# A change to a kernel

A Trainium2 kernel in raw Bass. Each change is traced through the code before it is run; then its result is given, and at the end why.

## The inputs

From the reference program:

~~~python
kernel_name = 'mk_gnn_resnorm_d4_gnn_r32_0b03c5'
~~~

The reference program's inputs, by name, type and shape:

~~~text
x: float32 [3125, 16]
src: int32 [100000]
dst: int32 [100000]
edge_attr_16: float32 [100000, 16]
edge_attr_2: float32 [100000, 2]
edge_attr_3: float32 [100000, 3]
edge_attr_48: float32 [100000, 48]
L1_gnn_fc0_w1: float32 [48, 48]
L1_gnn_fc0_b1: float32 [48]
L1_gnn_fc0_w2: float32 [48, 320]
L1_gnn_fc0_b2: float32 [320]
L1_gnn_fc1_w1: float32 [48, 48]
L1_gnn_fc1_b1: float32 [48]
L1_gnn_fc1_w2: float32 [48, 320]
L1_gnn_fc1_b2: float32 [320]
L1_gnn_bn0_gs: float32 [16]
L1_gnn_bn0_bs: float32 [16]
L1_gnn_bn0_gv: float32 [4]
L1_gnn_bn1_gs: float32 [16]
L1_gnn_bn1_bs: float32 [16]
L2_gnn_W_enet: float32 [2, 256]
L2_gnn_b_enet: float32 [256]
L2_gnn_W_root: float32 [16, 16]
L2_gnn_bias: float32 [16]
L2_gnn_gamma: float32 [16]
L2_gnn_beta: float32 [16]
L3_gnn_W1: float32 [16, 16]
L3_gnn_b1: float32 [16]
L3_gnn_W2: float32 [16, 16]
L3_gnn_b2: float32 [16]
~~~

## The kernel

This version passes the check below. Parts that the changes do not touch are left out, as marked.

~~~python
from contextlib import ExitStack
import concourse.bass as bass
from concourse import mybir
ALU = mybir.AluOpType
ACT = mybir.ActivationFunctionType
AX = mybir.AxisListType
F32 = mybir.dt.float32
BF16 = mybir.dt.bfloat16
F16 = mybir.dt.float16
I32 = mybir.dt.int32
F32R = mybir.dt.float32r
RMAX = bass.bass_isa.ReduceOp.max
# ... lines 13 to 19 left out
SUP = T * P
NSUP = 98
EP = NSUP * SUP
PAIRS = NSUP // 2
# ... lines 24 to 45 left out
QUADS = PAIRS // 2
# ... lines 47 to 54 left out
assert PAIRS % 2 == 1 and NSUP % 2 == 0 and NSUP % R == 2 and EP >= E and NP_ > N
# ... lines 56 to 60 left out
def build(nc, a):
    with ExitStack() as ctx:
        def sb(name, shape, dt=F32):
            return ctx.enter_context(nc.sbuf_tensor(name, shape, dt))
        def sem(name):
            return ctx.enter_context(nc.semaphore(name))
# ... lines 67 to 89 left out
        src_v = sb("src_v", [P, NSUP, T])
        src_n = sb("src_n", [P, NSUP, T])
        rhat = sb("rhat", [P, NSUP, T, 3])
        rn = sb("rn", [P, NSUP, T])
# ... lines 94 to 97 left out
        rsq = xtf[:, 0:NSUP * T * 3]
# ... lines 99 to 110 left out
        blk = sb("blk", [P, 2, NSUP])
# ... lines 112 to 114 left out
        blk2 = sb("blk2", [P, 2, PAIRS])
        win2 = sb("win2", [P, PAIRS], I32)
        win = sb("win", [P, NSUP], I32)
        neg_dst = rn
# ... lines 119 to 122 left out
        ht = sb("ht", [P, 2, SUP])
# ... lines 124 to 139 left out
        w2 = [sb(f"w2_{l}", [P, 2, MJ * D]) for l in range(2)]
        par = sb("par", [P, 9, D])
        GS0, BS0, GV0, GS1, BS1, B2, GA, BE, C1 = range(9)
        c2 = sb("c2", [P, D])
        wst = sb("wst", [P, 2 * D])
        gw1 = sb("gw1", [P, P])
        gw2 = sb("gw2", [P, P])
        x = sb("x", [P, NB, D])
        acc = sb("acc", [P, NB, 64])
        accf = acc[0:NSUP, :, :].rearrange("p q f -> p (q f)")
        row_i = accf[:, 0:SUP].bitcast(I32)
        row_v = accf[:, SUP:SUP + SUP // 2].bitcast(F16)
        row_f = xtf[0:NSUP, 0:SUP]
        row_h = xtf[0:NSUP, SUP:2 * SUP]
        t1 = sb("t1", [P, NB, 32])
        t2 = sb("t2", [P, NB, 32])
        r1 = sb("r1", [P, NB])
        rcd = sb("rcd", [P, NB])
        rcs = sb("rcs", [P, NB])
        dinv = sb("dinv", [P, NB])
        tab = sb("tab", [P, NB, 32])
        hh = sb("hh", [P, NB, D])
        stat = sb("stat", [P, 32])
        sm = sb("sm", [P, 32])
        sv = sb("sv", [P, 32])
        r1_root = sb("r1_root", [P, NB])
        r1_t = sb("r1_t", [P, NB])
        sv_root = sb("sv_root", [P, SW])
        sv_t = sb("sv_t", [P, SW])
        rn_root = xtf[:, 0:NSUP * T]
        rn_t = xtf[:, NSUP * T:2 * NSUP * T]
        ps = ctx.enter_context(nc.psum_tensor("ps", [P, 8, 512], F32))
        psf = ps[:, :, :].rearrange("p b n -> p (b n)")
        TBANK = [0, 1, 2, 3, 4, 6, 7]
        nm_banks = [0, 4, 5]
        s_par = sem("s_par")
# ... lines 176 to 181 stand in the diff
        s_x = sem("s_x")
        s_iota = sem("s_iota")
        s_dve = sem("s_dve")
        s_ext = sem("s_ext")
        s_extp = sem("s_extp")
        s_setup = sem("s_setup")
        s_node = sem("s_node")
        s_tab = sem("s_tab")
        s_tabr = sem("s_tabr")
        s_str = sem("s_str")
        s_sts = sem("s_sts")
        s_nmi = sem("s_nmi")
        s_nmt = sem("s_nmt")
        s_nmc = sem("s_nmc")
        s_nmo = sem("s_nmo")
        s_accd = sem("s_accd")
        s_step = sem("s_step")
        s_th = sem("s_th")
        s_sqi = sem("s_sqi")
        s_sqo = sem("s_sqo")
        s_thi = sem("s_thi")
        s_row = sem("s_row")
        s_rowv = sem("s_rowv")
        s_vtab = sem("s_vtab")
        s_fin = sem("s_fin")
        s_out = sem("s_out")
        oh_ready = [[sem(f"oh_ready{p}_{h}") for h in range(2)] for p in range(2)]
        dl_done = sem("dl_done")
        oh_used = [[sem(f"oh_used{p}_{h}") for h in range(2)] for p in range(2)]
        of_abs = {p: sem(f"of_abs{p}") for p in (3, 4)}
        of_ready = {p: sem(f"of_ready{p}") for p in (3, 4)}
        of_used = {p: sem(f"of_used{p}") for p in (3, 4)}
        od_ready = {p: sem(f"od_ready{p}") for p in (3, 4)}
        row_used = [sem(f"row_used{p}") for p in range(2)]
        ea_in = [sem(f"ea_in{r}") for r in range(R)]
        ea_hi = sem("ea_hi")
# ... lines 218 to 249 left out
        tabs = [nc.dram_tensor(f"table{p}", (P * TROW, w), F32, kind="Internal").ap()
# ... lines 251 to 262 left out
        def load_window(eng, s, table=None):
            word = eng.value_load((win if table is None else table)[0:1, bass.ds(s, 1)], min_val=0, max_val=(1 << 23) - 1)
# ... lines 265 to 269 left out
        def _(sp):
# ... lines 271 to 278 left out
            sp.dma_start(rhat[:, :, :, :].rearrange("p s t c -> p s (t c)"), e3).then_inc(s_idx0, 16)
# ... lines 280 to 284 left out
            for h in range(2):
                load_pair(1, 2 + h)
                part = slice(h * PAIRS, (h + 1) * PAIRS)
                sp.dma_start(ea2[:, part, :, :].rearrange("p s t c -> p s (t c)"), e2[:, part, :]).then_inc(s_idx0, 16)
# ... lines 289 to 303 left out
            with sp.Fori(3, PAIRS // R) as i:
                for r in range(R):
                    load_pair(i, r)
            load_pair(PAIRS // R, 0)
# ... lines 308 to 316 left out
            for p in range(2):
                for b in range(2):
# ... lines 319 to 323 left out
                    if p == 1:
                        for h in range(2):
                            sp.wait_ge(gl_in[0][b][h], PAIRS * 16 * (T // 2))
# ... lines 327 to 331 left out
                with sp.Fori(1, PAIRS) as i:
# ... lines 333 to 347 left out
            for k in range(2):
                load_vb(2, k, 2 * k + 1)
                for h in range(2):
                    sp.wait_ge(gl_in[1][k][h], PAIRS * 16 * (T // 2))
# ... lines 352 to 355 left out
                    refill(2, i, k)
            refill(2, QUADS, 0)
            def load_tail(p, b, s):
                n = TAIL[b]
                sp.dma_start(vb[:, b, 0:n * P], vtab[bass.ds(s, 1), SUP - n * P:SUP].broadcast_to([P, n * P]))\
                    .then_inc(vb_in[p][b], 16)
            for p in (3, 4):
                sp.wait_ge(oht_done[p - 1], (PAIRS if p == 3 else NSUP) * NC)
                for b in range(2):
                    load_tail(p, b, b)
                for r in range(R):
                    if p == 3 and r < 2:
                        sp.wait_ge(g_in[2][r], (QUADS + 1 - r) * 16 * T)
                    elif p == 4:
                        sp.wait_ge(g_in[3][r], (ROUNDS + (1 if r < 2 else 0)) * 16 * GPS[r % 2])
                    load_idx(p, r, r)
                store_table(p)
                def refill_ring(i, r, more):
                    s = i * R + r
                    sp.wait_ge(oht_done[p], s * NC + NC)
                    load_tail(p, r % 2, s + 2)
                    if more:
                        sp.wait_ge(g_in[p][r], (i + 1) * 16 * GPS[r % 2])
                        load_idx(p, r, s + R)
                with sp.Fori(0, ROUNDS - 1) as i:
                    for r in range(R):
                        refill_ring(i, r, True)
                for r in range(R):
                    refill_ring(ROUNDS - 1, r, r < 2)
            sp.wait_ge(s_fin, 1)
            full = N // P
            sp.dma_start(a["out"][0:full * P, :].rearrange("(q p) f -> p q f", p=P), x[:, 0:full, :]).then_inc(s_out, 16)
            sp.dma_start(a["out"][full * P:N, :], x[0:N - full * P, full, :]).then_inc(s_out, 16)
            sp.wait_ge(s_out, 32)
            sp.wait_ge(s_tab, 16 * 5)
        @block.gpsimd
# ... lines 392 to 397 stand in the diff
            def table_rows(ids, blocks, k):
                flat = ids[:, :, :].rearrange("p s t -> p (s t)")
                pool.wait_ge(s_blocks, k + 1)
                nc.gpsimd.tensor_scalar(blocks, blocks, -float(P * TROW - 1), None, ALU.mult).then_inc(s_rows, 1)
                nc.gpsimd.tensor_scalar(flat, flat, float(TROW), None, ALU.mult).then_inc(s_rows, 1)
                pool.wait_ge(s_rows, 3 * k + 2)
                nc.gpsimd.tensor_tensor(flat, flat, blocks, ALU.add).then_inc(s_rows, 1)
                pool.wait_ge(s_rows, 3 * k + 3)
            table_rows(dst_i, row_t[:, :], 0)
            pool.sem_inc(ea_lo, R)
            def rest_of(j, r):
                pool.wait_ge(ea_hi, j + 1)
                nc.gpsimd.tensor_tensor(ea16[:, r, :, :, :], ea16[:, r, :, :, :], vals[:, r, :, :, 0:D],
                                        ALU.subtract).then_inc(ea_rest, 1)
            def low_part(j, r):
                pool.wait_ge(ea_mid, j + 1)
                nc.gpsimd.tensor_tensor(vals[:, r, :, :, 2 * D + 1:3 * D + 1], ea16[:, r, :, :, :],
                                        vals[:, r, :, :, D + 1:2 * D + 1], ALU.subtract).then_inc(ea_lo, 1)
            rest_of(0, 0)
            with pool.Fori(0, PAIRS // R) as i:
                for r in range(R):
# ... lines 419 to 424 stand in the diff
                pool.sem_inc(s_step, 1)
                for t in range(T if p == 2 else GPS[b % 2]):
                    nc.gpsimd.indirect_dma_start(
                        out=(gb if p == 2 else gr)[:, b, t, 0:tabw[p]], out_offset=None, in_=tabs[p],
                        in_offset=bass.IndirectOffsetOnAxis(ap=idx[:, b, t:t + 1], axis=0)).then_inc(g_in[p][b], 16)
            def gather_half(p, b, seen, h):
                pool.sem_inc(s_step, 1)
                if h == 0:
                    pool.wait_ge(idx_in[p][b], seen * 16)
                    pool.sem_inc(s_step, 1)
                for t in range(h * (T // 2), (h + 1) * (T // 2)):
                    nc.gpsimd.indirect_dma_start(
                        out=gb[:, b, t, 0:tabw[p]], out_offset=None, in_=tabs[p],
                        in_offset=bass.IndirectOffsetOnAxis(ap=idx[:, b, t:t + 1], axis=0)).then_inc(gl_in[p][b][h], 16)
            for p in range(2):
                if p == 1:
                    table_rows(src_i, row_t[:, :], 1)
                pool.wait_ge(s_tab, 16 * (p + 1))
                for b in range(2):
                    for h in range(2):
                        gather_half(p, b, 1, h)
                with pool.Fori(1, PAIRS) as i:
                    for b in range(2):
                        for h in range(2):
                            pool.wait_ge(p_done[p], i * 8 + (4 * b + 2 * h - 6))
                            gather_half(p, b, i + 1, h)
            def gather_pair(i, k):
                pool.wait_ge(vp_done, (i * 2 + k) * 6 + 1)
                gather(2, k, i + 1)
            pool.wait_ge(s_tab, 16 * 3)
            with pool.Fori(0, QUADS) as i:
                for k in range(2):
                    gather_pair(i, k)
            gather_pair(QUADS, 0)
            for p in (3, 4):
                pool.wait_ge(s_tab, 16 * (p + 1))
# ... lines 461 to 469 left out
        def _(act):
            taken = [0]
            def root(out, in_):
                act.wait_ge(s_sqi, taken[0] + 1)
                nc.scalar.activation(out, in_, ACT.Sqrt).then_inc(s_sqo, 1)
                taken[0] += 1
            def node_root():
                root(r1_root[:, :], r1[:, :])
            def stat_root():
                root(sv_root[:, :], sv[:, 0:SW])
            def load_pair(r):
                for b in range(2):
                    nc.scalar.dma_start(ea16[:, r, b, :, :].rearrange("p t f -> p (t f)"), e16[2 * r + b, :, :]).then_inc(ea_in[r], 16)
            def high_part(j, r, seen):
                act.wait_ge(ea_in[r], seen * 32)
                act.wait_ge(row_used[0], j + 1)
                nc.scalar.activation(vals[:, r, :, :, 0:D], ea16[:, r, :, :, :], ACT.Copy).then_inc(ea_hi, 1)
            def mid_part(j, r):
                act.wait_ge(ea_rest, j + 1)
                nc.scalar.activation(vals[:, r, :, :, D + 1:2 * D + 1], ea16[:, r, :, :, :], ACT.Copy).then_inc(ea_mid, 1)
            def block_distance(j):
                lo, hi, off = load_window(act, j, win2)
                with act.Fori(lo, hi) as c:
                    c = nc.s_assert_within(c, 0, NB - 1, skip_runtime_bounds_check_because="a block index out of the window table")
                    turn = act.snap((off + c) & (R - 1), min_val=0, max_val=R - 1)
                    act.wait_ge(oh_ready[0][1], off + c + 1)
                    act.sem_inc(s_turn, 1)
                    nc.scalar.activation(dst_l[:, bass.ds(turn, 1), :, :].rearrange("p o h t -> p (o h t)"),
                                         dst_f[:, bass.ds(j * 2, 2), :].rearrange("p h t -> p (h t)"), ACT.Identity,
                                         bias=base_n[:, bass.ds(c, 1)]).then_inc(dl_done, 1)
            def feature_step(i, r, left):
                j = i * R + r
                block_distance(j)
                if left > 2:
                    high_part(j + 2, (r + 2) % R, i + 1 + (r + 2) // R)
                if left > 1:
                    mid_part(j + 1, (r + 1) % R)
            for r in range(R - 1):
                load_pair(r)
            high_part(0, 0, 1)
            high_part(1, 1, 1)
            mid_part(0, 0)
            act.wait_ge(s_setup, 1)
            act.sem_inc(dl_done, BIAS)
            with act.Fori(0, PAIRS // R - 1) as i:
                for r in range(R):
                    feature_step(i, r, R)
            for j in range(PAIRS - PAIRS % R - R, PAIRS):
# ... lines 518 to 524 stand in the diff
                    act.wait_ge(h_mm[l], s + 1)
                    nc.scalar.activation(ht[0:EH + EK + 1, b, 0:SUP // 2], ps[0:EH + EK + 1, 5, :], ACT.Relu,
                                         bias=b1[l][0:EH + EK + 1, 0:1]).then_inc(h_act[l], 1)
                def source_onehots(s, b, h):
                    t0, t1 = 4 * h, min(4 * h + 4, AT)
                    for t in range(t0, t1):
                        nc.scalar.activation(oh5[:, b, t, :], iota_f[:, 0:CW], ACT.Abs,
                                             bias=src_n[:, bass.ds(s, 1), t]).then_inc(a_abs[l], 1)
                    act.wait_ge(a_abs[l], s * AT + t1)
                    nc.scalar.activation(oh5[:, b, t0:t1, :], oh5[:, b, t0:t1, :].bitcast(F32),
                                         ACT.Relu, bias=ones[:, 0:1], scale=-1.0).then_inc(a_done[l], 1)
                def step(s, b, first, last):
                    if not first:
                        act.wait_ge(sc_mm[l], s * T - 4)
                    source_onehots(s, b, 0)
                    if not last:
                        if not (first and b == 0):
                            act.wait_ge(w_mm[l], s * 4)
                        hidden(s + 1, 1 - b)
                    if not first:
                        act.wait_ge(sc_mm[l], s * T)
                    source_onehots(s, b, 1)
                if l == 1:
                    act.wait_ge(w_mm[0], NSUP * 4)
                    act.wait_ge(sc_mm[0], (NSUP + 1) * T)
                hidden(0, 0)
                for b in range(2):
                    step(b, b, True, False)
                with act.Fori(1, PAIRS - 1) as i:
                    for b in range(2):
                        step(i * 2 + b, b, False, False)
                for b in range(2):
                    step(NSUP - 2 + b, b, False, b == 1)
                stat_root()
                if l == 1:
                    node_root()
            with act.Fori(0, PAIRS) as i:
# ... lines 562 to 568 left out
            for p in (3, 4):
                def window_onehots(i, r):
                    s = i * R + r
                    lo, hi, off = load_window(act, s)
                    with act.Fori(lo, hi) as c:
                        c = nc.s_assert_within(c, 0, NB - 1, skip_runtime_bounds_check_because="a block index out of the window table")
# ... lines 575 to 598 left out
        def _(pe):
            def zero_bank(bk):
                return nc.tensor.matmul(ps[:, bk, :], zeros[:, 0:P], zeros[:, :], start=True, stop=False, skip_group_check=True)
            def pair_windows(w, j, rhs_of, out_of):
                lo, hi, off = load_window(pe, j, win2)
                with pe.Fori(lo, hi) as c:
                    c = nc.s_assert_within(c, 0, NB - 1, skip_runtime_bounds_check_because="a block index out of the window table")
# ... lines 606 to 646 left out
            def mean_step(j, r):
                lo, hi, off = load_window(pe, j, win2)
                pe.wait_ge(ea_lo, j + (R + 1))
                with pe.Fori(lo, hi) as c:
                    c = nc.s_assert_within(c, 0, NB - 1, skip_runtime_bounds_check_because="a block index out of the window table")
# ... lines 652 to 660 left out
            with pe.Fori(0, PAIRS // R) as i:
                for r in range(R):
                    mean_step(i * R + r, r)
            mean_step(PAIRS - 1, 0)
            nc.tensor.matmul(ps[:, 6, 0:32], zeros[:, 0:P], zeros[:, 0:32], start=True, stop=True).then_inc(s_accd, 1)
            pe.wait_ge(s_par, 16 * 21)
            for l in range(2):
# ... lines 668 to 690 left out
                def weights(s, b, t, first):
# ... lines 692 to 697 left out
                    mm = nc.tensor.matmul(ps[:, WPAIR[l][t // 2 % 2] + c, 0:MJ * D],
                                          ht[:, b, (t // 2) * P:(t // 2 + 1) * P], w2[l][:, c, :], start=True, stop=True)
# ... lines 700 to 716 left out
                with pe.Fori(1, PAIRS - 1) as i:
                    for b in range(2):
                        step(i * 2 + b, b, i + 1, False, False)
                for b in range(2):
                    step(NSUP - 2 + b, b, PAIRS, False, b == 1)
# ... lines 722 to 763 left out
            edge_step(PAIRS - 1, QUADS, 0, False)
# ... lines 765 to 769 left out
            for p in (3, 4):
# ... lines 771 to 799 left out
                            for n in range(3):
                                mm = nc.tensor.matmul(psf[:, bass.ds(at, AW)], ohs(t), mk[:, r % 2, t - GPS[r % 2], n * AW:(n + 1) * AW],
                                                      start=False, stop=False, skip_group_check=True)
                    return mm
                def step(i, r, ahead):
                    s = i * R + r
                    if ahead:
                        gather_tiles(s + 1, 1 - r % 2)
                    lo, hi, off = load_window(pe, s)
                    pe.wait_ge(g_in[p][r], (i + 1) * 16 * GPS[r % 2])
                    pe.wait_ge(mk_done[p], s * 3 + 6)
                    with pe.Fori(lo, hi) as c:
                        c = nc.s_assert_within(c, 0, NB - 1, skip_runtime_bounds_check_because="a block index out of the window table")
                        turn = pe.snap((off + c) & (R - 1), min_val=0, max_val=R - 1)
                        pe.wait_ge(of_ready[p], off + c + 1)
                        pe.wait_ge(od_ready[p], off + c + 1)
                        scatter_tiles(sums_of(c), lambda t: oh_f[:, bass.ds(turn, 1), t, :].rearrange("p o n -> p (o n)"), r)                            .then_inc(of_used[p], 1)
                    idle_matmul().then_inc(sc_done[p], 1)
                gather_tiles(0, 0)
                with pe.Fori(0, ROUNDS) as i:
                    for r in range(R):
                        step(i, r, True)
                for r in range(2):
                    step(ROUNDS, r, r == 0)
                idle_matmul().then_inc(s_accd, 1)
                if p == 3:
                    node_product(2, lambda q, m: hh[:, q:q + m, :].rearrange("p q f -> p (q f)"), P // D, gw2)
        @block.vector
        def _(dve):
            V = nc.vector
            chain = [0]
            def link(ins):
                chain[0] += 1
                ins.then_inc(s_dve, 1)
                dve.wait_ge(s_dve, chain[0])
            def bc(ap, n):
                return repeat(ap, len(ap.shape), n)
# ... lines 837 to 842 stand in the diff
                link(V.scalar_tensor_tensor(out=root, in0=root, scalar=0.5, in1=tmp, op0=ALU.mult, op1=ALU.add))
            link(V.memset(zeros[:, :], 0.0))
            link(V.memset(ones[:, :], 1.0))
            link(V.memset(vals[:, :, :, :, D:D + 1], 1.0))
            link(V.memset(parts[0][:, :, :, MF:MF + 1].bitcast(F32), 1.0))
            link(V.memset(parts[0][:, :, :, 2 * MF + 1:2 * MF + 2].bitcast(F32), 0.0))
            link(V.memset(eat[:, :, :], 0.0))
            for l in range(2):
                link(V.memset(w1[l][:, :], 0.0))
                link(V.memset(w2[l][:, :, :], 0.0))
            dve.sem_inc(s_pad, 1)
            link(V.memset(stat[:, :], 0.0))
            dve.wait_ge(s_iota, 2)
            link(V.tensor_copy(iota_f[:, :], iota_i[:, :]))
            link(V.tensor_copy(iota_8[:, :, :], bc(iota_f[:, 0:P], T)))
            link(V.tensor_scalar(base_n[:, :], iota_f[:, 0:NB], -float(P), None, ALU.mult))
            link(V.tensor_copy(pid_f[:, :], pid_i[:, :]))
            link(V.tensor_scalar(ident[:, :], iota_f[:, 0:P], pid_f[:, 0:1], None, ALU.is_equal))
            link(V.tensor_scalar(node_id[:, :], iota_f[:, 0:NB], float(P), pid_f[:, 0:1], ALU.mult, ALU.add))
            link(V.tensor_scalar(mask[:, :], node_id[:, :], float(N), None, ALU.is_lt))
            dve.wait_ge(s_dst, 16)
            link(V.tensor_copy(dst_f[:, :, :], dst_i[:, :, :]))
            link(V.tensor_scalar(neg_dst[:, :, :], dst_f[:, :, :], -1.0, None, ALU.mult))
            link(V.tensor_reduce(ext[:, 0, :], dst_f[:, :, :], AX.X, ALU.max))
            V.tensor_reduce(ext[:, 1, :], neg_dst[:, :, :], AX.X, ALU.max).then_inc(s_ext, 1)
            V.tensor_scalar(row_t[:, :], dst_i[:, :, :].rearrange("p s t -> p (s t)"), 7, None,
                            ALU.logical_shift_right).then_inc(s_blocks, 1)
            dve.wait_ge(s_extp, 1)
            link(V.tensor_copy(ext_i[:, 0, :], extp[:, 0, :]))
            link(V.tensor_scalar(ext_i[:, 1, :], extp[:, 1, :], -1.0, None, ALU.mult))
            link(V.tensor_scalar(blk_i[:, :, :], ext_i[:, :, :], 7, None, ALU.logical_shift_right))
# ... lines 874 to 880 stand in the diff
                link(V.tensor_tensor_scan(cu, ones[:, 0:n], cn, 0.0, ALU.mult, ALU.add))
                link(V.tensor_tensor(cu, cu, cn, ALU.subtract))
                link(V.tensor_tensor(cu, cu, bl[:, 1, :], ALU.subtract))
                link(V.tensor_scalar(wf, bl[:, 0, :], 32.0, 32.0 + 1024.0 * BIAS, ALU.mult, ALU.add))
                link(V.tensor_tensor(wf, wf, bl[:, 1, :], ALU.add))
# ... lines 886 to 891 stand in the diff
            link(V.memset(sv[:, :], 1.0))
            V.memset(sm[:, :], 0.0).then_inc(s_setup, 1)
            def one_sup(ap3, s):
                return ap3[:, bass.ds(s, 1), :].rearrange("p o t -> p (o t)")
            def pair_onehots(w, j):
                lo, hi, off = load_window(dve, j, win2)
                with dve.Fori(lo, hi) as c:
                    c = nc.s_assert_within(c, 0, NB - 1, skip_runtime_bounds_check_because="a block index out of the window table")
                    for h in range(2):
                        dve.wait_ge(oh_used[w][h], off + c + 1)
                        cols = repeat(iota_f[:, bass.ds(c * P, P)], 1, T)
                        V.tensor_tensor(oh_r[:, h, :, :], bc(one_sup(dst_f, j * 2 + h), P), cols,
                                        ALU.is_equal).then_inc(oh_ready[w][h], 1)
            word = dve.alloc_register()
            dve.reg_mov(word, dve.value_load(win2[0:1, 0:1], min_val=0, max_val=(1 << 23) - 1))
            def mean_onehots(j, more):
                bounds = dve.snap(word, min_val=0, max_val=(1 << 23) - 1)
                lo = dve.snap(bounds & 31, min_val=0, max_val=NB - 1)
                hi = dve.snap((bounds >> 5) & 31, min_val=1, max_val=NB)
                off = dve.snap(bounds >> 10, min_val=0, max_val=4096)
                with dve.Fori(lo, hi) as c:
                    turn = dve.snap((off + c) & (R - 1), min_val=0, max_val=R - 1)
                    dve.wait_ge(dl_done, off + c + 1)
                    for h in range(2):
                        dve.wait_ge(oh_used[0][h], off + c + 1)
                        V.tensor_tensor(oh_p[:, h, :, :], dst_l[:, bass.ds(turn, 1), h, :].broadcast_to([P, P, T]), iota_8[:, :, :],
                                        ALU.is_equal).then_inc(oh_ready[0][h], 1)
                        if h == 1 and more:
                            dve.reg_mov(word, dve.value_load(win2[0:1, bass.ds(j + 1, 1)], min_val=0, max_val=(1 << 23) - 1))
            with dve.Fori(0, PAIRS - 1) as j:
                mean_onehots(j, True)
            mean_onehots(PAIRS - 1, False)
            def layer_norm(xx):
                link(V.tensor_reduce(r1[:, :], xx, AX.X, ALU.add))
                link(V.scalar_tensor_tensor(out=xx, in0=bc(r1[:, :], D), scalar=-1.0 / D, in1=xx, op0=ALU.mult, op1=ALU.add))
                link(V.tensor_tensor(t2[:, :, 0:D], xx, xx, ALU.mult))
                link(V.tensor_reduce(r1[:, :], t2[:, :, 0:D], AX.X, ALU.add))
                roots[0] += 1
                V.tensor_scalar(r1[:, :], r1[:, :], 1.0 / D, EPS, ALU.mult, ALU.add).then_inc(s_sqi, 1)
                square_root(r1[:, :], r1_root[:, :], r1_t[:, :], roots[0])
# ... lines 932 to 940 left out
            def node_sum(src, n):
                V.tensor_reduce(stat[:, 0:n], src.rearrange("p q f -> p f q"), AX.X, ALU.add).then_inc(s_str, 1)
# ... lines 943 to 949 left out
            def centred(xx):
# ... lines 951 to 953 left out
                link(V.tensor_tensor(t2[:, :, 0:D], xx, xx, ALU.mult))
                node_sum(t2[:, :, 0:D], D)
                roots[0] += 1
                V.tensor_scalar(sv[:, 0:D], ps[:, 5, 0:D], 1.0 / N, EPS, ALU.mult, ALU.add).then_inc(s_sqi, 1)
                square_root(sv[:, 0:SW], sv_root[:, :], sv_t[:, :], roots[0])
                link(V.reciprocal(sv[:, 0:SW], sv_root[:, :]))
            def scaled(xx, g, b_):
                link(V.tensor_tensor(sv[:, 0:D], sv[:, 0:D], par[:, g, :], ALU.mult))
                link(V.tensor_tensor(xx, xx, over_nodes(sv[:, 0:D], D), ALU.mult))
                link(V.tensor_tensor(xx, xx, over_nodes(par[:, b_, :], D), ALU.add))
            def batch_norm(xx, g, b_):
                node_sum(xx, D)
                centred(xx)
                scaled(xx, g, b_)
            dve.wait_ge(s_accd, 1)
            dve.wait_ge(s_x, 16)
            dve.wait_ge(s_par, 16 * 21)
            a0 = psf[:, 0:NB * 64].rearrange("p (q f) -> p q f", f=64)
            V.tensor_scalar(r1[:, :], a0[:, :, D], 1.0, None, ALU.add).then_inc(s_sqi, 1)
            square_root(r1[:, :], r1_root[:, :], r1_t[:, :], 1)
            link(V.reciprocal(dinv[:, :], r1_root[:, :]))
            link(V.tensor_scalar(rcd[:, :], a0[:, :, D], 1.0, None, ALU.max))
            link(V.reciprocal(rcd[:, :], rcd[:, :]))
            link(V.tensor_copy(t1[:, :, 0:D], a0[:, :, 0:D]))
            link(V.tensor_tensor(t1[:, :, 0:D], t1[:, :, 0:D], a0[:, :, D + 1:2 * D + 1], ALU.add))
            link(V.tensor_tensor(t1[:, :, 0:D], t1[:, :, 0:D], a0[:, :, 2 * D + 1:3 * D + 1], ALU.add))
            link(V.tensor_tensor(t1[:, :, 0:D], t1[:, :, 0:D], bc(rcd[:, :], D), ALU.mult))
            link(V.tensor_tensor(x[:, :, :], x[:, :, :], t1[:, :, 0:D], ALU.add))
            layer_norm(x[:, :, :])
            V.tensor_copy(tab[:, :, 0:D], x[:, :, :]).then_inc(s_tabr, 1)
            dve.sem_inc(s_node, 1)
            dve.wait_ge(s_src, 16)
            link(V.tensor_copy(src_f[:, :, :], src_i[:, :, :]))
            link(V.tensor_scalar(src_h[:, :, :], src_f[:, :, :], float(CW), None, ALU.is_ge))
            for k in range(2, NH):
                link(V.scalar_tensor_tensor(out=src_h[:, :, :], in0=src_f[:, :, :], scalar=float(k * CW),
                                            in1=src_h[:, :, :], op0=ALU.is_ge, op1=ALU.add))
            link(V.scalar_tensor_tensor(out=src_v[:, :, :], in0=src_h[:, :, :], scalar=-float(CW),
                                        in1=src_f[:, :, :], op0=ALU.mult, op1=ALU.add))
            link(V.tensor_scalar(src_n[:, :, :], src_v[:, :, :], -1.0, None, ALU.mult))
# ... lines 994 to 1012 stand in the diff
                L = W + 1 if l == 0 else W
                J_ = MJ if l == 0 else D
                m0 = NV if l == 0 else 0
                def products_of(s, b, g, first):
                    dve.wait_ge(w_mm[l], s * 4 + g + 1)
                    if g % 2 == 0 and not (first and b == 0):
                        dve.wait_ge(r_done[l], s * 2 + (g // 2 - 1))
                    xin = gb[:, b, 2 * g:2 * g + 2, 0:D] if l == 0 else gb[:, b, 2 * g:2 * g + 2, 12:32]
                    k = WPAIR[l][g % 2]
                    wv = ps[:, k:k + 2, 0:MJ * D].rearrange("p t (j i) -> p t j i", j=J_)
                    pv = prod[:, 2 * g:2 * g + 2, :].rearrange("p t (j i) -> p t j i", j=J_)
                    V.tensor_tensor(pv, wv, repeat(xin, 2, J_), ALU.mult).then_inc(p_done[l], 1)
                def reduce_half(s, b, h, first):
                    dve.wait_ge(p_done[l], s * 4 + 2 * h + 2)
                    if not first:
                        dve.wait_ge(m_lo[l], s * 2 + (h - 3))
                    pv = prod[:, 4 * h:4 * h + 4, :].rearrange("p t (j i) -> p t j i", j=J_)
                    V.tensor_reduce(msg[:, b, 4 * h:4 * h + 4, 0:J_], pv, AX.X, ALU.add).then_inc(r_done[l], 1)
                def vectors(s, b, h):
                    dve.wait_ge(r_done[l], s * 2 + h + 1)
                    rh = rhat[:, bass.ds(s, 1), 4 * h:4 * h + 4, :].rearrange("p o t c -> p (o t) c")
                    V.tensor_tensor(msg[:, b, 4 * h:4 * h + 4, MJ:MJ + 12].rearrange("p t (j c) -> p t j c", c=3),
                                    bc(msg[:, b, 4 * h:4 * h + 4, 0:NV], 3), repeat(rh, 2, NV),
                                    ALU.mult).then_inc(q_done[l], 1)
                def split_half(s, b, h, early):
                    if l == 0:
                        dve.wait_ge(q_done[l], s * 2 + h + 1)
                    else:
                        dve.wait_ge(r_done[l], s * 2 + h + 1)
                    if not early:
                        dve.wait_ge(o_done[l], s * 2 + (h - 3))
                    V.tensor_copy(parts[l][:, b, 4 * h:4 * h + 4, 0:W],
                                  msg[:, b, 4 * h:4 * h + 4, m0:m0 + W]).then_inc(m_hi[l], 1)
                def low_half(s, b, h):
                    dve.wait_ge(m_hi[l], s * 2 + h + 1)
                    V.tensor_tensor(parts[l][:, b, 4 * h:4 * h + 4, L:L + W], msg[:, b, 4 * h:4 * h + 4, m0:m0 + W],
# ... lines 1049 to 1057 left out
                def step(s, b, n, first):
                    prior = not (first and b == 0)
                    dve.wait_ge(gl_in[p][b][0], n * 16 * (T // 2))
                    def first_vectors(h):
                        rh = rhat[:, s, 4 * h:4 * h + 4, :]
# ... lines 1063 to 1065 left out
                        link(V.tensor_reduce(gb[:, b, 4 * h:4 * h + 4, 28:32], vprod[:, 4 * h:4 * h + 4, :, :], AX.X, ALU.add))
                    if l == 1 and first:
                        first_vectors(0)
                    elif l == 1:
                        dve.wait_ge(gl_in[p][b][1], n * 16 * (T // 2))
                        rh = rhat[:, bass.ds(s, 1), :, :].rearrange("p o t c -> p (o t) c")
# ... lines 1072 to 1074 left out
                        V.tensor_reduce(gb[:, b, :, 28:32], vprod[:, :, :, :], AX.X, ALU.add).then_inc(q_done[l], 1)
# ... lines 1076 to 1089 left out
                    V.tensor_scalar(oh5[:, b, AT, :], iota_f[:, 0:CW], src_v[:, bass.ds(s, 1), AT], None,
# ... lines 1091 to 1103 left out
                    reduce_half(s, b, 1, first)
                    low_half(s, b, 0)
                    if l == 0:
                        vectors(s, b, 1)
                for b in range(2):
                    step(b, b, 1, True)
                with dve.Fori(1, PAIRS) as i:
                    for b in range(2):
                        step(i * 2 + b, b, i + 1, False)
                split_half(NSUP - 1, 1, 1, False)
                spread_half(NSUP - 1, 1, 0, False)
                low_half(NSUP - 1, 1, 1)
                spread_half(NSUP - 1, 1, 1, False)
                dve.wait_ge(s_accd, l + 2)
                if l == 0:
                    t1c = t1[:, :, :].rearrange("p (h c) f -> p c h f", c=NC)
                    rcc = rcs[:, :].rearrange("p (h c) -> p c h", c=NC)
                    av = ps[:, 0:NC, 0:NH * MP[0]].rearrange("p c (h f) -> p c h f", h=NH)
                    link(V.tensor_scalar(rcc, av[:, :, :, MF], 1.0, None, ALU.max))
                    link(V.tensor_copy(t1c[:, :, :, 0:MF], av[:, :, :, 0:MF]))
                    link(V.tensor_tensor(t1c[:, :, :, 0:MF], t1c[:, :, :, 0:MF], av[:, :, :, MF + 1:2 * MF + 1], ALU.add))
                    link(V.reciprocal(rcs[:, :], rcs[:, :]))
                    link(V.tensor_tensor(rcs[:, :], rcs[:, :], mask[:, :], ALU.mult))
                    link(V.tensor_tensor(t1[:, :, 0:MF], t1[:, :, 0:MF], bc(rcs[:, :], MF), ALU.mult))
                    link(V.tensor_scalar(tab[:, :, 12:MF], t1[:, :, 0:D], 0.25, None, ALU.mult))
                    link(V.tensor_scalar(tab[:, :, 0:12], t1[:, :, D:MF], 0.25 * 3.0 ** 0.5, None, ALU.mult))
                    link(V.tensor_reduce(stat[:, 0:D], tab[:, :, 12:MF].rearrange("p q f -> p f q"), AX.X, ALU.add))
                    link(V.tensor_tensor(t2[:, :, 0:12], tab[:, :, 0:12], tab[:, :, 0:12], ALU.mult))
                    V.tensor_reduce(stat[:, D:MF], t2[:, :, 0:12].rearrange("p q f -> p f q"), AX.X, ALU.add).then_inc(s_str, 1)
                    stats[0] += 1
                    dve.wait_ge(s_sts, stats[0])
                    link(V.tensor_reduce(sv[:, D:SW], ps[:, 5, D:MF].rearrange("p (j c) -> p j c", c=3), AX.X, ALU.add))
                    link(V.tensor_scalar(sv[:, D:SW], sv[:, D:SW], 1.0 / (3 * N), EPS, ALU.mult, ALU.add))
                    centred(tab[:, :, 12:MF])
                    link(V.tensor_tensor(sv[:, D:SW], sv[:, D:SW], par[:, GV0, 0:NV], ALU.mult))
                    link(V.tensor_copy(sm[:, 0:12].rearrange("p (j c) -> p j c", c=3), bc(sv[:, D:SW], 3)))
                    scaled(tab[:, :, 12:MF], GS0, BS0)
# ... lines 1141 to 1146 stand in the diff
                    for k in range(2, NH):
                        link(V.scalar_tensor_tensor(out=row_h, in0=row_f, scalar=float(k * CW), in1=row_h,
                                                    op0=ALU.is_ge, op1=ALU.add))
                    V.scalar_tensor_tensor(out=row_v, in0=row_h, scalar=-float(CW), in1=row_f,
                                           op0=ALU.mult, op1=ALU.add).then_inc(s_rowv, 1)
                else:
                    t1c = t1[:, :, :].rearrange("p (h c) f -> p c h f", c=NC)
                    W5 = NH * MP[1]
                    for k, c0, c1 in ((0, 0, 3), (1, 3, NC)):
                        av = ps[:, k, 0:(c1 - c0) * W5].rearrange("p (c h f) -> p c h f", h=NH, f=MP[1])
                        link(V.tensor_copy(t1c[:, c0:c1, :, 0:D], av[:, :, :, 0:D]))
                        link(V.tensor_tensor(t1c[:, c0:c1, :, 0:D], t1c[:, c0:c1, :, 0:D], av[:, :, :, D:2 * D], ALU.add))
                    link(V.tensor_tensor(t1[:, :, 0:D], t1[:, :, 0:D], bc(rcs[:, :], D), ALU.mult))
                    batch_norm(t1[:, :, 0:D], GS1, BS1)
                    link(V.tensor_tensor(x[:, :, :], x[:, :, :], t1[:, :, 0:D], ALU.add))
                    layer_norm(x[:, :, :])
                    dve.wait_ge(s_tab, 32)
                    V.tensor_copy(tab[:, :, 0:D], x[:, :, :]).then_inc(s_tabr, 1)
                    table_parts(x[:, :, :])
                    dve.sem_inc(s_node, 1)
            def node_product(k, n, meanwhile):
                F = P // n
                groups = -(-NB // n)
                for j in range(-(-groups // 4)):
                    dve.wait_ge(s_nmt, nm_banks[k] + j + 1)
                    full = min(4, NB // n - 4 * j)
                    if full > 0:
                        ins = V.tensor_copy(xt[:, 4 * j:4 * j + full, :],
                                            ps[:, TBANK[j], 0:full * P].rearrange("k (n c) -> k n c", c=P))
                    if 4 * j + full < min(4 * j + 4, groups):
                        m = NB % n
                        if full > 0:
                            ins.then_inc(s_dve, 1)
                            chain[0] += 1
                        ins = V.tensor_copy(xt[0:m * F, 4 * j + full, :], ps[0:m * F, TBANK[j], full * P:(full + 1) * P])
                    ins.then_inc(s_nmc, 1)
# ... lines 1183 to 1199 left out
            def edge_network():
# ... lines 1201 to 1215 left out
                def select_rows(j, k, g):
# ... lines 1217 to 1226 left out
                    V.tensor_reduce(gx[:, k, 4 * g:4 * g + 4, :],
                                    mkf[:, k, 4 * g:4 * g + 4, :].rearrange("p t (h f) -> p t f h", h=NH),
                                    AX.X, ALU.add).then_inc(rd_done, 1)
# ... lines 1230 to 1246 left out
                step(PAIRS - 1, QUADS, 0, False)
# ... lines 1248 to 1259 left out
            def convolution(p):
# ... lines 1261 to 1272 left out
                def window_onehots(s, bounds):
                    lo, hi, off = bounds
                    with dve.Fori(lo, hi) as c:
                        c = nc.s_assert_within(c, 0, NB - 1, skip_runtime_bounds_check_because="a block index out of the window table")
# ... lines 1277 to 1298 left out
            for p in range(2, 5):
# ... lines 1300 to 1330 left out
                else:
                    for bk in range(-(-NB // ABANK)):
                        q, n = bk * ABANK, min(ABANK, NB - bk * ABANK)
                        link(V.tensor_reduce(t2[:, q:q + n, 0:D],
                                             ps[:, bk, 0:n * AW].rearrange("p (q g f) -> p q f g", g=NH, f=D),
                                             AX.X, ALU.add))
# ... lines 1337 to 1414 left out
~~~

## The check

Each version is built for the chip and then run in the instruction-level simulator with its race detector on. The run must end, and the outputs must be finite and agree with the reference within bounds. A version can fail by a data race, a semaphore race, a deadlock, NaN or inf, wrong values, a read of memory that it has not written, or a refusal by the build. The simulator fills memory that was never written with NaN and refuses most reads of bytes that still belong to an earlier tile.

## Change 1, to the kernel above

~~~diff
--- before.py
+++ after.py
@@ -176,6 +176,10 @@
         s_pad = sem("s_pad")
         s_dst = sem("s_dst")
         s_rows = sem("s_rows")
+        s_ones = sem("s_ones")
+        s_sq = sem("s_sq")
+        s_rn = sem("s_rn")
+        s_rno = sem("s_rno")
         s_blocks = sem("s_blocks")
         s_src = sem("s_src")
         s_idx0 = sem("s_idx0")
@@ -392,6 +396,7 @@
         def _(pool):
             nc.gpsimd.iota(iota_i[:, :], [[1, NP_]], base=0, channel_multiplier=0).then_inc(s_iota, 1)
             nc.gpsimd.iota(pid_i[:, :], [[0, 1]], base=0, channel_multiplier=1).then_inc(s_iota, 1)
+            nc.gpsimd.memset(ht[:, :, :], 1.0).then_inc(s_ones, 1)
             pool.wait_ge(s_ext, 1)
             nc.gpsimd.partition_all_reduce(extp[:, :, :].rearrange("p a s -> p (a s)"),
                                            ext[:, :, :].rearrange("p a s -> p (a s)"), P, RMAX).then_inc(s_extp, 1)
@@ -419,6 +424,15 @@
                     rest_of(i * R + (r + 1), (r + 1) % R)
                     low_part(i * R + r, r)
             low_part(PAIRS - 1, 0)
+            rv = rhat[:, :, :, :].rearrange("p s t c -> p (s t) c")
+            rnf = rn[:, :, :].rearrange("p s t -> p (s t)")
+            rq = rsq.rearrange("p (n c) -> p n c", c=3)
+            pool.wait_ge(s_idx0, 48)
+            nc.gpsimd.tensor_tensor(rq, rv, rv, ALU.mult).then_inc(s_sq, 1)
+            pool.wait_ge(s_sq, 1)
+            nc.gpsimd.tensor_tensor(rnf, rq[:, :, 0], rq[:, :, 1], ALU.add).then_inc(s_sq, 1)
+            pool.wait_ge(s_sq, 2)
+            nc.gpsimd.tensor_tensor(rnf, rnf, rq[:, :, 2], ALU.add).then_inc(s_rn, 1)
             def gather(p, b, seen):
                 pool.sem_inc(s_step, 1)
                 pool.wait_ge(idx_in[p][b], seen * 16)
@@ -518,7 +532,9 @@
                 feature_step(j // R, j % R, PAIRS - j)
             node_root()
             node_root()
-            root(rn_root, rn[:, :, :].rearrange("p s t -> p (s t)"))
+            act.wait_ge(s_rn, 1)
+            act.wait_ge(s_ones, 1)
+            nc.scalar.activation(rn_root, rn[:, :, :].rearrange("p s t -> p (s t)"), ACT.Sqrt).then_inc(s_rno, 1)
             act.wait_ge(s_par, 16 * 21)
             for l in range(2):
                 def hidden(s, b):
@@ -837,6 +853,8 @@
             roots = [1]
             def square_root(v, root, tmp, k):
                 dve.wait_ge(s_sqo, k)
+                newton_root(v, root, tmp)
+            def newton_root(v, root, tmp):
                 link(V.tensor_scalar(tmp, root, 1e-30, None, ALU.max))
                 link(V.reciprocal(tmp, tmp))
                 link(V.scalar_tensor_tensor(out=tmp, in0=tmp, scalar=0.5, in1=v, op0=ALU.mult, op1=ALU.mult))
@@ -874,7 +892,7 @@
             link(V.tensor_copy(blk[:, :, :], blk_i[:, :, :]))
             link(V.tensor_reduce(blk2[:, 0, :], blk[:, 0, :].rearrange("p (j b) -> p j b", b=2), AX.X, ALU.max))
             link(V.tensor_reduce(blk2[:, 1, :], blk[:, 1, :].rearrange("p (j b) -> p j b", b=2), AX.X, ALU.min))
-            for bl, table, n in ((blk, win, NSUP), (blk2, win2, PAIRS)):
+            def block_table(bl, table, n):
                 cn, cu, wf = cnt_w[:, 0:n], cum_w[:, 0:n], win_f[:, 0:n]
                 link(V.tensor_tensor(cn, bl[:, 0, :], bl[:, 1, :], ALU.subtract))
                 link(V.tensor_scalar(cn, cn, 1.0, None, ALU.add))
@@ -886,6 +904,7 @@
                 link(V.tensor_scalar(cu, cu, 1024.0, None, ALU.mult))
                 link(V.tensor_tensor(wf, wf, cu, ALU.add))
                 link(V.tensor_copy(table[:, :], wf))
+            block_table(blk2, win2, PAIRS)
             for w in range(2):
                 for h in range(2):
                     dve.sem_inc(oh_ready[w][h], BIAS + (R if w == 0 else 0))
@@ -994,19 +1013,15 @@
             dve.wait_ge(s_rows, 3)
             V.tensor_scalar(row_t[:, :], src_i[:, :, :].rearrange("p s t -> p (s t)"), 7, None,
                             ALU.logical_shift_right).then_inc(s_blocks, 1)
-            link(V.memset(ht[:, :, :], 1.0))
             link(V.tensor_scalar(pid_c[:, :], iota_f[:, 0:NC], float(P), pid_f[:, 0:1], ALU.mult, ALU.add))
             dve.wait_ge(s_idx0, 48)
             rv = rhat[:, :, :, :].rearrange("p s t c -> p (s t) c")
             rnf = rn[:, :, :].rearrange("p s t -> p (s t)")
-            rq = rsq.rearrange("p (n c) -> p n c", c=3)
-            link(V.tensor_tensor(rq, rv, rv, ALU.mult))
-            V.tensor_reduce(rnf, rq, AX.X, ALU.add).then_inc(s_sqi, 1)
-            square_root(rnf, rn_root, rn_t, 3)
+            dve.wait_ge(s_rno, 1)
+            newton_root(rnf, rn_root, rn_t)
             link(V.tensor_scalar(rnf, rn_root, 1e-12, None, ALU.add))
             link(V.reciprocal(rnf, rnf))
             link(V.tensor_tensor(rv, rv, bc(rnf, 3), ALU.mult))
-            roots[0] += 1
             for l in range(2):
                 p = l
                 W = MF if l == 0 else D
@@ -1141,6 +1156,7 @@
                     V.tensor_tensor(tab[:, :, 0:12], tab[:, :, 0:12], over_nodes(sm[:, 0:12], 12), ALU.mult).then_inc(s_tabr, 1)
                     dve.sem_inc(s_node, 1)
                     link(V.tensor_scalar(rcs[:, :], rcs[:, :], float(MJ) ** -0.5, None, ALU.mult))
+                    block_table(blk, win, NSUP)
                     dve.wait_ge(s_row, 16)
                     link(V.tensor_copy(row_f, row_i))
                     link(V.tensor_scalar(row_h, row_f, float(CW), None, ALU.is_ge))
~~~

### Trace

1. The diff, in order.
- Semaphores `s_ones`, `s_sq`, `s_rn`, `s_rno` are added.
- Pool gains a memset of `ht` at its start.
- After `low_part(PAIRS - 1, 0)`, Pool gains three tensor_tensor ops: `rhat` squared into `rsq` (a view of `xtf`), then two adds into `rn`.
- ACT replaces `root(rn_root, ...)` by waits on `s_rn` and `s_ones` and a direct Sqrt that raises `s_rno`.
- `square_root` is split, with `newton_root` holding the arithmetic.
- The loop over two tables becomes `block_table`; only `blk2`/`win2` stays in setup.
- DVE loses the `ht` memset, the squares, the reduce with its `s_sqi` increment, the wait on the third root and `roots[0] += 1`.
- `block_table(blk, win, NSUP)` moves to the end of layer 0.

2. Are the new Pool operands legal and ordered? The operands are SBUF fp32 views, and `rq[:, :, 0]` steps 3 elements (12 bytes), slow but aligned. The Trainium skill warns that consecutive Pool instructions are not a barrier between cores. Here each op works within its own partitions, and `pool.wait_ge(s_sq, 1)` and `wait_ge(s_sq, 2)` separate producer from reader anyway. `s_sq` reaches 1, then 2, from Pool alone. `s_rn` reaches 1 on the last add. This closes.

3. Does Pool overwrite `rn` while it is still `neg_dst`? DVE writes `neg_dst` under `link` and reads it in `V.tensor_reduce(ext[:, 1, :], neg_dst[:, :, :], ...).then_inc(s_ext, 1)`. Pool passes `pool.wait_ge(s_ext, 1)` long before. This closes. `rhat` arrives by SP DMA on `s_idx0`; the printed increments are 16 for `rhat` and 16 for each of two `ea2` halves, so 48 is the full count and no partial completion satisfies it.

4. `rn_root` is `xtf[:, 0:784]` and `rsq` is `xtf[:, 0:2352]`. ACT writes `rn_root` after `s_rn` is 1, which follows the last read of `rq`. DVE writes `rn_t`, `xtf[:, 784:1568]`, after `s_rno` is 1, which follows `s_rn`. DVE's writes to `rnf` and `rv` also follow, since ACT's read of `rn` raised `s_rno`. What else `xt` may share is in left-out lines; the printed uses (`node_product`, `row_f`) come later.

5. Do the root counters still agree? ACT: two `node_root()` calls bring `taken` to 2; the direct Sqrt touches neither `s_sqi` nor `taken`. DVE: the degree root uses k = 1, `layer_norm` makes `roots[0]` 2. The next DVE increment is the third of `s_sqi`, in layer 0's `centred`, with `roots[0]` 3; ACT's `stat_root` waits for `taken[0] + 1` = 3. The counts agree, so no hang arises here.

6. `ht`: Pool's memset raises `s_ones`; ACT waits for it before its first `hidden` writes `ht`. PE reads `ht` as weights, and ACT's `h_act` carries that order onward. The rows ACT does not write hold 1.0. Whether another name shares `ht` during the mean stage is not printed.

7. Is `win` needed before the end of layer 0? The mean stage uses `win2` on ACT, PE and DVE. `win` is read through `load_window(act, s)` and `load_window(pe, s)` in p = 3, 4. DVE writes `win` under `link` before the `s_sqi` increments of layer 1; ACT waits for those in the layer 1 `stat_root` and `node_root`. `blk` has its own allocation. `ones[:, 0:n]` was read at n = 98 before. No fault shows.

8. The removed third `s_sqi` must be checked for everything it ordered. In the earlier version ACT's `root(rn_root, ...)` waited for `s_sqi` = 3. DVE raised that only after, in program order and with `link` waits:
- the `src_f`, `src_h`, `src_v` chain;
- `link(V.tensor_scalar(src_n[:, :, :], src_v[:, :, :], -1.0, None, ALU.mult))`;
- the `ht` memset;
- the squares.

So that wait also published `src_n` to ACT.

9. Who reads `src_n`? ACT, in `source_onehots`: `nc.scalar.activation(oh5[:, b, t, :], iota_f[:, 0:CW], ACT.Abs, bias=src_n[:, bass.ds(s, 1), t])`. First trip: l = 0, s = 0, b = 0, h = 0, t = 0 to 3, called as the first act of `step(0, 0, True, False)`, with `first` true so that no `sc_mm` wait applies.

10. Is there another edge from DVE's `src_n` write to that read? ACT's waits after the mean stage are `s_sqi` 1, `s_sqi` 2, `s_rn` 1, `s_ones` 1, `s_par` 336, then `h_mm[0]` 1.
- `s_sqi` 2 is raised inside `layer_norm(x[:, :, :])`, before `dve.wait_ge(s_src, 16)` and the whole source chain.
- `s_rn` depends on Pool's mean loop, `s_idx0` and `s_ext`; Pool reaches it before `table_rows(src_i, ...)`, so not on `s_blocks` 2.
- `s_ones` comes at Pool's start. `s_par` counts DMAs.
- `h_mm[0]` comes from PE; its waits lie in left-out lines. The natural DVE signal there is `s_node` 1, which DVE raises before `dve.wait_ge(s_src, 16)`. Between `src_n` and the layer 0 steps the printed DVE increments are `s_blocks`, which Pool takes, and the private `s_dve`.

No printed edge covers the read.

11. Does timing close it instead? After `layer_norm`'s second root DVE still has the Newton step, the rest of the norm, the `tab` copy, then `src_f`, `src_h`, the k loop, `src_v` and `src_n`, each over 98 * 8 = 784 elements per partition. ACT after `s_sqi` 2 has one 784-element Sqrt and one 512-column Relu. Formerly DVE and ACT met at the third root; now they run apart, and ACT may read `src_n` while it is unwritten or being written. `src_n` is an allocation of its own, so an early read would also meet NaN bytes.

12. `oh5` tile AT is built by DVE from `src_v`, on the same engine under `link`, so that reader stays ordered. DVE's `dve.wait_ge(s_rno, 1)` orders ACT before DVE, the opposite direction to what `src_n` needs.

13. Weighing: counters, aliases of `rn`/`rsq`, the `ht` handoff and the later `win` all close on printed lines. The one open access is ACT's bias read of `src_n` in layer 0, whose only printed order was the removed `s_sqi` increment. An unseen PE wait before `h_mm[0]` could restore it, though no suitable DVE semaphore is printed. The forecast is a data race on `src_n`, with a read of unwritten bytes as the same fault's other face.

Verdict before the run: it fails with a data race (chance of passing: 20 in 100).

### Result

The version read memory that it had not written, or went out of bounds.

~~~text
RuntimeError: Attempt to read data for sbuf tensor src_n (id: 17) accessed memory that's uninitialized
~~~

## Trying a fix

Steps 8 to 10 found this fault: the uninitialized tensor `src_n` (id 17) is the `bias` ACT reads in `source_onehots`, once ordered by the third `s_sqi`. The repair must signal ACT from DVE after the `src_n` write; a separate semaphore leaves the root counts alone.

~~~diff
--- before.py
+++ after.py
@@ -181,4 +181,5 @@
         s_rn = sem("s_rn")
         s_rno = sem("s_rno")
+        s_srcn = sem("s_srcn")
         s_blocks = sem("s_blocks")
         s_src = sem("s_src")
@@ -537,4 +538,5 @@
             nc.scalar.activation(rn_root, rn[:, :, :].rearrange("p s t -> p (s t)"), ACT.Sqrt).then_inc(s_rno, 1)
             act.wait_ge(s_par, 16 * 21)
+            act.wait_ge(s_srcn, 1)
             for l in range(2):
                 def hidden(s, b):
@@ -1011,4 +1013,5 @@
                                         in1=src_f[:, :, :], op0=ALU.mult, op1=ALU.add))
             link(V.tensor_scalar(src_n[:, :, :], src_v[:, :, :], -1.0, None, ALU.mult))
+            dve.sem_inc(s_srcn, 1)
             dve.wait_ge(s_rows, 3)
             V.tensor_scalar(row_t[:, :], src_i[:, :, :].rearrange("p s t -> p (s t)"), 7, None,
~~~

`link` makes DVE wait for the `src_n` write before it raises `s_srcn`, and ACT waits for 1 before either layer. The Sqrt and its `s_rno` precede that wait, and DVE reaches the increment without needing `s_rno`, so no cycle arises. One more semaphore is unlikely to pass the limit. The larger risk is a hidden second fault: an alias of `xtf` or of the table scratch in left-out lines, or an earlier reader of `win`. Chance of passing: 80 in 100.

The patched version passed the check.

The run confirms that the printed edge closes the fault; it was not run on a chip. The patch cures the fault and keeps change 1 whole, with the Sqrt and `s_rno` ahead of the new wait. It also holds `hidden(0, 0)` until DVE's source chain is done, as the old wait for the third root did: that call does not read `src_n`, so the wait could stand just before the first `source_onehots`.

## Why change 1 failed

The deciding rule is in the Trainium skill's architecture overview: engines run in parallel and synchronize only through semaphores. Before the change, ACT's wait for the third root protected the bias read, because DVE raised that count after the linked write. A chip would be exposed too: an early bias read takes whatever bytes lie there, so wrong one-hots are possible.

The trace in hindsight. Steps 8 to 11 reached the cause; the forecast outcome did not follow from them. Step 13 ranked "a data race on `src_n`" first and called the unwritten read "the same fault's other face". `src_n` has its own allocation and one printed write, so a reader that arrives before that write meets unwritten memory. Step 11 had listed DVE's long remaining work against ACT's two instructions, but left out when `s_rn` arrives, after Pool's three large operations. The verdict assumed that the race report would come first.

Step 13 also says that the aliases and the `ht` handoff "all close on printed lines". Steps 4 and 6 had left open what else shares `xt` and `ht`, because those lines are left out. The doubt that step 13 left, an unseen PE wait before `h_mm[0]`, did not restore the order: the failing run reported the unwritten read, and the patched version, which adds only the direct edge, passed.

To carry over. When a semaphore wait is removed or replaced, list every buffer the old wait published to the waiting engine and look for another chain of waits that covers each one; for an uncovered buffer with a single write, an early reader meets unwritten memory, so weigh that outcome beside a race.
